# A change to a kernel

A Trainium2 kernel in raw Bass. Each change is traced through the code before it is run; then its result is given, and at the end why.

## The inputs

From the reference program:

~~~python
kernel_name = 'mk_xattn_seq_d1_seqx_r2_659d9c'
~~~

The reference program's inputs, by name, type and shape:

~~~text
x: float32 [4, 2048, 640]
ctx_2048: float32 [4, 128, 1024]
fside_Bx4x4_0: float32 [4, 4, 4]
L0_xattn_w_q: float32 [640, 640]
L0_xattn_w_k: float32 [1024, 640]
L0_xattn_w_v: float32 [1024, 640]
L0_xattn_w_k_ip: float32 [1024, 640]
L0_xattn_w_v_ip: float32 [1024, 640]
L0_xattn_w_out: float32 [640, 640]
L0_xattn_b_out: float32 [640]
~~~

## The kernel

This version passes the check below. Parts that the changes do not touch are left out, as marked.

~~~python
from contextlib import ExitStack
import numpy as np
import concourse.bass as bass
from concourse import mybir
F32 = mybir.dt.float32
F32R = mybir.dt.float32r
ALU = mybir.AluOpType
ACT = mybir.ActivationFunctionType
AX_X = mybir.AxisListType.X
P = 128
B, S, D, C = 4, 2048, 640, 1024
HEADS, DH = 20, 32
KEYS, TEXT, IP = 128, 120, 8
BOXES = 4
W = 512
J = P // DH
G = HEADS // J
RT = W // P
TILES = B * S // W
TPB = S // W
CK = C // P
NEG = -10000.0
SCALE = float(DH) ** -0.5
STACK = 3 * DH + 1
IPROWS = 3 * J * IP
TURNED = IPROWS + J
GRID_W, GRID_H = 64, 32
assert GRID_W * GRID_H == S
def wait(engine, sem, value):
    if isinstance(value, int) and value <= 0:
        return
    engine.wait_ge(sem, value)
def snap(engine, value):
    return value if isinstance(value, int) else engine.snap(value)
def xattn_kernel(nc, xT, ctxT, boxes, gx, gy, ident, wq, wk, wv, wkip, wvip, wo, bo, outT):
    def scratch(name, shape, dt):
        return nc.dram_tensor(name, shape, dt, kind="Internal").ap()
# ... lines 38 to 40 left out
    vip_hi_d = scratch("vip_hi_d", (B, IP, D), F32)
    vip_lo_d = scratch("vip_lo_d", (B, IP, D), F32)
    with ExitStack() as ctx:
        def sb(name, shape, dt=F32, where=None):
            return (where or ctx).enter_context(nc.sbuf_tensor(name, shape, dt))
        def sem(name):
            return ctx.enter_context(nc.semaphore(name))
        wq_hi = sb("wq_hi", [P, G, D], F32R)
        wq_lo = sb("wq_lo", [P, G, D], F32R)
        wo_hi = sb("wo_hi", [P, G, D], F32R)
        wo_lo = sb("wo_lo", [P, G, D], F32R)
        bias = sb("bias", [P, G])
        idn = sb("idn", [P, P])
        mask = sb("mask", [P, TILES * RT, IP])
        x_sb = sb("x_sb", [P, 2 * G * W])
        x_loaded = [sem(f"x_loaded{k}") for k in range(G)]
# ... lines 57 to 59 left out
        attention(nc, ctx, sb, sem, xT, x_sb, x_loaded, outT, wq_hi, wq_lo, wo_hi, wo_lo, bias, idn, mask,
                  kt_hi_d, kt_lo_d, v_d, vip_hi_d, vip_lo_d)
def keys_and_values(nc, ctx, sb, sem, xT, x_sb, x_loaded, ctxT, boxes, gx, gy, ident, wq, wk, wv, wkip, wvip, wo, bo,
                    wq_hi, wq_lo, wo_hi, wo_lo, bias, idn, mask,
                    kt_hi_d, kt_lo_d, v_d, vip_hi_d, vip_lo_d):
    HALF = D // 2
    BANKS = 8
    ALL_TEXT = B * TEXT
    with ExitStack() as temp:
        ctx_sb = sb("ctx_sb", [P, CK, B * KEYS], F32, temp)
        w_a = sb("w_a", [P, CK, D], F32, temp)
        w_b = sb("w_b", [P, CK, D], F32, temp)
        w_c = sb("w_c", [P, CK, D], F32, temp)
        w_raw = sb("w_raw", [P, G, D], F32, temp)
        kt_hi = sb("kt_hi", [P, G, B * KEYS], F32R, temp)
        kt_lo = sb("kt_lo", [P, G, B * KEYS], F32R, temp)
        v_sb = sb("v_sb", [TEXT, B, D], F32, temp)
        vip_hi = sb("vip_hi", [B * IP, D], F32R, temp)
        vip_lo = sb("vip_lo", [B * IP, D], F32R, temp)
        box = sb("box", [P, B, BOXES * 4], F32, temp)
        grid_x = sb("grid_x", [P, 1], F32, temp)
        grid_y = sb("grid_y", [P, B * BOXES, S // P], F32, temp)
        inside = sb("inside", [P, B, S // P, BOXES], F32, temp)
        test_x = sb("test_x", [P, B, BOXES, 2], F32, temp)
        test_y = sb("test_y", [P, 2, S // P], F32, temp)
        anybox = sb("anybox", [P, B, S // P], F32, temp)
        bank = [temp.enter_context(nc.psum_tensor(f"kv_bank{i}", [P, W], F32)) for i in range(BANKS)]
        raw_loaded = [sem("wq_loaded"), sem("wo_loaded")]
        small_loaded = sem("small_loaded")
        chunk_loaded = [sem(f"chunk_loaded{k}") for k in range(CK)]
        w_loaded = {n: sem(f"{n}_loaded") for n in ("wkip", "wv", "wvip")}
        text_used = sem("text_used")
        group_mm = sem("kv_group_mm")
        group_read = sem("kv_group_read")
        group_lo = sem("kv_group_lo")
        raw_hi = sem("raw_hi")
        raw_lo = sem("raw_lo")
        mask_step = sem("mask_step")
        stored = sem("kv_stored")
        K_BANKS, V_BANKS, IP_BANKS = G, 2 * B, 2
        FILLS = K_BANKS + V_BANKS + IP_BANKS
        with nc.Block() as block:
            @block.sync
            def _(sp):
                for k in range(CK):
                    rows = slice(k * P, (k + 1) * P)
                    sp.dma_start(ctx_sb[:, k, :], ctxT[rows, :]).then_inc(chunk_loaded[k], 16)
                    sp.dma_start(w_a[:, k, :], wk[rows, :]).then_inc(chunk_loaded[k], 16)
                sp.dma_start(w_b[:, :, :], wkip.rearrange("(k p) n -> p k n", p=P)).then_inc(w_loaded["wkip"], 16)
                sp.dma_start(w_c[:, :, :], wv.rearrange("(k p) n -> p k n", p=P)).then_inc(w_loaded["wv"], 16)
                sp.dma_start(w_raw[:, :, :], wq.rearrange("(k p) n -> p k n", p=P)).then_inc(raw_loaded[0], 16)
                sp.dma_start(idn[:, :], ident).then_inc(small_loaded, 16)
                sp.dma_start(bias[:, :], bo.rearrange("(p g) -> p g", g=G)).then_inc(small_loaded, 16)
                sp.dma_start(grid_x[:, :], gx).then_inc(small_loaded, 16)
                sp.dma_start(grid_y[:, :, :], gy).then_inc(small_loaded, 16)
                sp.dma_start(box[:, :, :].rearrange("p b n -> p (b n)"),
                             boxes.to_broadcast([P, B * BOXES * 4])).then_inc(small_loaded, 16)
                sp.wait_ge(text_used, 1)
                sp.dma_start(w_a[:, :, :], wvip.rearrange("(k p) n -> p k n", p=P)).then_inc(w_loaded["wvip"], 16)
                sp.wait_ge(raw_hi, 1)
                sp.wait_ge(raw_lo, 1)
                sp.dma_start(w_raw[:, :, :], wo.rearrange("(k p) n -> p k n", p=P)).then_inc(raw_loaded[1], 16)
                for k in range(G):
                    sp.dma_start(x_sb[:, k * W:(k + 1) * W], xT[k * P:(k + 1) * P, 0:W]).then_inc(x_loaded[k], 16)
                sp.wait_ge(group_read, K_BANKS)
                sp.dma_start(kt_hi_d, kt_hi[:, :, :].bitcast(F32)).then_inc(stored, 16)
                sp.wait_ge(group_lo, K_BANKS)
                sp.dma_start(kt_lo_d, kt_lo[:, :, :].bitcast(F32)).then_inc(stored, 16)
                sp.wait_ge(group_read, K_BANKS + V_BANKS)
                sp.dma_start(v_d.rearrange("b p n -> p b n"), v_sb[:, :, :]).then_inc(stored, 16)
                sp.wait_ge(group_read, FILLS)
                sp.dma_start(vip_hi_d.rearrange("b k n -> (b k) n"), vip_hi[:, :].bitcast(F32)).then_inc(stored, 16)
                sp.wait_ge(group_lo, K_BANKS + IP_BANKS)
                sp.dma_start(vip_lo_d.rearrange("b k n -> (b k) n"), vip_lo[:, :].bitcast(F32)).then_inc(stored, 16)
                sp.wait_ge(stored, 5 * 16)
            @block.tensor
            def _(pe):
                for k in range(CK):
                    pe.wait_ge(chunk_loaded[k], 2 * 16)
                    for g in range(G):
                        last = nc.tensor.matmul(bank[g][:, 0:ALL_TEXT], w_a[:, k, g * P:(g + 1) * P],
                                                ctx_sb[:, k, 0:ALL_TEXT], start=k == 0, stop=k == CK - 1)
                last.then_inc(text_used, 1)
                pe.wait_ge(w_loaded["wkip"], 16)
                for g in range(G):
                    for k in range(CK):
                        last = nc.tensor.matmul(bank[g][:, ALL_TEXT:], w_b[:, k, g * P:(g + 1) * P],
                                                ctx_sb[:, k, ALL_TEXT:], start=k == 0, stop=k == CK - 1)
                    last.then_inc(group_mm, 1)
                pe.wait_ge(w_loaded["wv"], 16)
                for n in range(K_BANKS, FILLS):
                    if n >= BANKS:
                        pe.wait_ge(group_read, n - BANKS + 1)
                        pe.wait_ge(group_lo, min(n - BANKS + 1, K_BANKS))
                    half = (n - K_BANKS) % 2
                    if n < K_BANKS + V_BANKS:
                        b = (n - K_BANKS) // 2
                        for k in range(CK):
                            last = nc.tensor.matmul(bank[n % BANKS][0:TEXT, 0:HALF], ctx_sb[:, k, b * TEXT:(b + 1) * TEXT],
                                                    w_c[:, k, half * HALF:(half + 1) * HALF],
                                                    start=k == 0, stop=k == CK - 1)
                    else:
                        pe.wait_ge(w_loaded["wvip"], 16)
                        for k in range(CK):
                            last = nc.tensor.matmul(bank[n % BANKS][0:B * IP, 0:HALF], ctx_sb[:, k, ALL_TEXT:],
                                                    w_a[:, k, half * HALF:(half + 1) * HALF],
                                                    start=k == 0, stop=k == CK - 1)
                    last.then_inc(group_mm, 1)
            @block.scalar
            def _(act):
                def split_raw(i, hi):
                    act.wait_ge(raw_loaded[i], 16)
                    nc.scalar.activation(hi[:, :, :], w_raw[:, :, :], ACT.Copy).then_inc(raw_hi, 1)
                for g in range(G):
                    act.wait_ge(group_mm, g + 1)
                    nc.scalar.activation(kt_hi[:, g, :], bank[g][:, :], ACT.Copy).then_inc(group_read, 1)
                split_raw(0, wq_hi)
                for n in range(K_BANKS, FILLS):
                    act.wait_ge(group_mm, n + 1)
                    half = (n - K_BANKS) % 2
                    part = slice(half * HALF, (half + 1) * HALF)
                    if n < K_BANKS + V_BANKS:
                        nc.scalar.activation(v_sb[:, (n - K_BANKS) // 2, part], bank[n % BANKS][0:TEXT, 0:HALF],
                                             ACT.Copy).then_inc(group_read, 1)
                    else:
                        nc.scalar.activation(vip_hi[:, part], bank[n % BANKS][0:B * IP, 0:HALF],
                                             ACT.Copy).then_inc(group_read, 1)
                    if n == K_BANKS + 1:
                        split_raw(1, wo_hi)
            @block.vector
            def _(dve):
                steps = 0
                def step(instruction):
                    nonlocal steps
                    steps += 1
                    instruction.then_inc(mask_step, 1)
                    dve.wait_ge(mask_step, steps)
                dve.wait_ge(small_loaded, 5 * 16)
                bv = box[:, :, :].rearrange("p b (m c) -> p b m c", m=BOXES)
                nc.vector.tensor_scalar(test_x[:, :, :, 0], bv[:, :, :, 0], grid_x[:, 0:1], None, ALU.is_le)
                step(nc.vector.tensor_scalar(test_x[:, :, :, 1], bv[:, :, :, 2], grid_x[:, 0:1], None, ALU.is_ge))
                step(nc.vector.tensor_tensor(test_x[:, :, :, 0], test_x[:, :, :, 0], test_x[:, :, :, 1], ALU.mult))
                for b in range(B):
                    for m in range(BOXES):
                        nc.vector.tensor_scalar(test_y[:, 0, :], grid_y[:, 0, :], bv[:, b, m, 1:2],
                                                test_x[:, b, m, 0:1], ALU.is_ge, ALU.mult)
                        step(nc.vector.tensor_scalar(test_y[:, 1, :], grid_y[:, 0, :], bv[:, b, m, 3:4],
                                                     None, ALU.is_le))
                        step(nc.vector.tensor_tensor(inside[:, b, :, m], test_y[:, 0, :], test_y[:, 1, :],
                                                     ALU.mult))
                step(nc.vector.tensor_reduce(anybox[:, :, :], inside[:, :, :, :], AX_X, ALU.max))
                rows = mask[:, :, :].rearrange("p (b r) k -> p b r k", b=B)
                for m in range(BOXES):
                    nc.vector.tensor_scalar(rows[:, :, :, m], anybox[:, :, :], NEG, None, ALU.mult)
                step(nc.vector.tensor_scalar(rows[:, :, :, BOXES:IP], inside[:, :, :, :], -NEG, NEG,
                                             ALU.mult, ALU.add))
                for g in range(G):
                    dve.wait_ge(group_read, g + 1)
                    nc.vector.tensor_tensor(kt_lo[:, g, :], bank[g][:, :], kt_hi[:, g, :].bitcast(F32),
                                            ALU.subtract).then_inc(group_lo, 1)
                for i, (hi, lo) in enumerate(((wq_hi, wq_lo), (wo_hi, wo_lo))):
                    dve.wait_ge(raw_loaded[i], 16)
                    dve.wait_ge(raw_hi, i + 1)
                    nc.vector.tensor_tensor(lo[:, :, :], w_raw[:, :, :], hi[:, :, :].bitcast(F32),
                                            ALU.subtract).then_inc(raw_lo, 1)
                for half in range(2):
                    n = K_BANKS + V_BANKS + half
                    dve.wait_ge(group_read, n + 1)
                    part = slice(half * HALF, (half + 1) * HALF)
                    nc.vector.tensor_tensor(vip_lo[:, part], bank[n % BANKS][0:B * IP, 0:HALF],
                                            vip_hi[:, part].bitcast(F32), ALU.subtract).then_inc(group_lo, 1)
def attention(nc, ctx, sb, sem, xT, x_sb, x_loaded, outT, wq_hi, wq_lo, wo_hi, wo_lo, bias, idn, mask,
              kt_hi_d, kt_lo_d, v_d, vip_hi_d, vip_lo_d):
    out_sb = sb("out_sb", [P, 2, W])
    x_hi = sb("x_hi", [P, G, W], F32R)
    x_lo = sb("x_lo", [P, G, W], F32R)
    q_hi = sb("q_hi", [P, 2, W], F32R)
# ... lines 237 to 257 left out
    v_sb = sb("v_now", [TEXT, D])
    vst = sb("vst", [IPROWS, G, P], F32R)
    def psum(name):
        return ctx.enter_context(nc.psum_tensor(name, [P, W], F32))
    q_bank = psum("q_bank")
    a_bank = [psum(f"a_bank{i}") for i in range(2)]
    s_bank = ctx.enter_context(nc.psum_tensor("s_bank", [P, 2, W], F32))
# ... lines 265 to 275 left out
    ipv_mm, turned, out_mm, x_used = sem("ipv_mm"), sem("turned"), sem("out_mm"), sem("x_used")
    q_hi_done, exp_done, rows_copied = sem("q_hi_done"), sem("exp_done"), sem("rows_copied")
    ln_done, rough_done = sem("ln_done"), sem("rough_done")
    ip_exp_done, att_hi_done, x_hi_done = sem("ip_exp_done"), sem("att_hi_done"), sem("x_hi_done")
# ... lines 280 to 285 left out
    ip_p_done, att_lo_done, x_lo_done = sem("ip_p_done"), sem("att_lo_done"), sem("x_lo_done")
    UNITS = TILES * G
    CLEARED = 7
    KB_DMAS, KST_DMAS, V_DMAS, VST_DMAS = 3 * J, 3, 1, 3 * J
    def earlier(t, g, lag):
        return (t, g - lag) if g >= lag else (t - 1, g - lag + G)
    def no_more(count):
        return min(count, UNITS) if isinstance(count, int) else count
    def stores_before(t, m):
        return t * len(range(m % 2, G, 2)) + m // 2
    def x_slot(t, k):
        return (t % 2) * (G * W) + k * W
    def runs(t, g):
        return not isinstance(t, int) or 0 <= t < TILES
    def has_next(t):
        return not isinstance(t, int) or t < TILES - 1
    def batches(t):
        return t // TPB + 1
    def over_tiles(engine, iteration):
        iteration(0)
        with engine.Fori(1, TILES) as t:
            iteration(t)
        iteration(TILES)
    with nc.Block() as block:
        @block.sync
        def _(sp):
            def load_x(t, k):
                column = snap(sp, t * W)
                slot = snap(sp, x_slot(t, k))
                wait(sp, out_done, G * (t - 2) + k + 1)
                sp.dma_start(x_sb[:, bass.ds(slot, W)],
                             xT[k * P:(k + 1) * P, bass.ds(column, W)]).then_inc(x_loaded[k], 16)
            def store(t, m):
                column = snap(sp, t * W)
                sp.wait_ge(out_done, G * t + m + 1)
                sp.dma_start(outT[m * P:(m + 1) * P, bass.ds(column, W)],
                             out_sb[:, m % 2, :]).then_inc(out_stored[m % 2], 16)
            def load_kb(b):
                wait(sp, bound_mm, RT * G * TPB * b)
                for j in range(J):
                    rows = slice(j, P, J)
                    sp.dma_start(kb[rows, :, j * TEXT:(j + 1) * TEXT].bitcast(F32),
                                 kt_hi_d[rows, :, bass.ds(b * TEXT, TEXT)]).then_inc(kb_loaded, 16)
                    at = J * TEXT + j * IP
                    sp.dma_start(kb[rows, :, at:at + IP].bitcast(F32),
                                 kt_hi_d[rows, :, bass.ds(B * TEXT + b * IP, IP)]).then_inc(kb_loaded, 16)
                    sp.dma_start(kb_lo[rows, :, j * IP:(j + 1) * IP].bitcast(F32),
                                 kt_lo_d[rows, :, bass.ds(B * TEXT + b * IP, IP)]).then_inc(kb_loaded, 16)
            def load_kst(b):
                wait(sp, score_mm, 2 * G * TPB * b)
                for i, src in enumerate((kt_hi_d, kt_hi_d, kt_lo_d)):
                    sp.dma_start(kst[i * DH:(i + 1) * DH, :, :, :].bitcast(F32).rearrange("r j g n -> r (j g) n"),
                                 src[:, :, bass.ds(b * TEXT, TEXT)]).then_inc(kst_loaded, 16)
            def load_v(b):
                wait(sp, pv_mm, G * TPB * b)
                sp.dma_start(v_sb[:, :], v_d[b, :, :]).then_inc(v_loaded, 16)
            def load_vst(b):
                wait(sp, ipv_mm, G * TPB * b)
# ... lines 344 to 349 left out
            def iteration(t, batch=None):
                front = runs(t, 0)
                for g in range(G):
                    if g == 0 and batch is not None:
                        load_kb(batch)
                    if g == 2 and batch is not None:
                        load_kst(batch)
                    if g == 3 and batch is not None:
                        load_v(batch)
                    if front:
                        for i, (src, made) in enumerate(((q_hi, q_hi_done), (q_lo, q_lo_done), (q_hi, q_hi_done))):
                            if i < 2:
                                sp.wait_ge(made, G * t + g + 1)
                            sp.dma_start(stack[i * DH:(i + 1) * DH, g, :, :].bitcast(F32), src[:, g % 2, :].bitcast(F32)
                                         ).then_inc(q_stacked[g], 16)
                    if g == 3 and batch is not None:
                        load_vst(batch)
                    if g == 3:
                        for m in range(G):
                            if runs(t - 1, 0):
                                store(t - 1, m)
                            if front and has_next(t):
                                load_x(t + 1, m)
                    ta, ga = earlier(t, g, 1)
                    if runs(ta, ga):
                        sp.wait_ge(rows_copied, G * t + g)
                        sp.dma_start(stack[3 * DH:STACK, ga, :, :].bitcast(F32),
                                     by_row[IPROWS:TURNED, :].bitcast(F32)).then_inc(m_stacked[ga], 16)
# ... lines 378 to 391 left out
        def _(pe):
# ... lines 393 to 449 left out
            def ip_values(t, g):
                pe.wait_ge(sums_read, G * t + g + 1)
                pe.wait_ge(rows_copied, G * t + g + 3)
                if g == 0:
                    pe.wait_ge(vst_loaded, 16 * VST_DMAS * batches(t))
                nc.tensor.matmul(l_bank[:, :], vst[:, g, :], by_row[0:IPROWS, :], start=True, stop=True
                                 ).then_inc(ipv_mm, 1)
            def turn(t, g):
# ... lines 458 to 467 left out
                for rt in range(RT):
                    last = nc.tensor.transpose(t_bank[0:TURNED, rt * P:(rt + 1) * P], by_query[:, rt, :],
                                               idn[:, :])
                last.then_inc(turned, 1)
            def output(t):
                for m in range(G):
# ... lines 474 to 481 left out
                    for k in range(G):
# ... lines 483 to 487 left out
                        last = nc.tensor.matmul(bank[:, :], wo_hi[:, k, cols], att_hi[:, k, :],
                                                start=False, stop=k == G - 1)
                    last.then_inc(out_mm, 1)
            def iteration(t):
                for g in range(G):
                    now, a, s, c = (t, g), earlier(t, g, 1), earlier(t, g, 3), earlier(t, g, 4)
                    if runs(*s):
                        score(*s, 0)
                    if runs(*now):
                        project(*now, 0)
                        project(*now, 1)
                    if runs(*a):
                        bound(*a, 0)
                        bound(*a, 1)
                    if runs(*now):
                        project(*now, 2)
                    if runs(*s):
                        score(*s, 1)
                    if runs(*now):
                        project(*now, 3)
                    if runs(*c):
                        ip_values(*c)
                    if runs(*a):
                        bound(*a, 2)
                    if runs(*now):
                        project(*now, 4)
                    if runs(*a):
                        bound(*a, 3)
                    if g == 3 and runs(t - 1, 0):
                        output(t - 1)
                    if runs(*s):
                        values(*s)
                    if runs(*a) or runs(*s):
                        turn(t, g)
            over_tiles(pe, iteration)
        @block.scalar
        def _(act):
            def exps(t, g, pair):
                u = G * t + g
                act.wait_ge(score_mm, 2 * u + pair + 1)
                wait(act, pv_mm, u)
                nc.scalar.activation(probs[:, 2 * pair:2 * pair + 2, :], s_bank[0:TEXT, :, :], ACT.Exp,
                                     scale=SCALE).then_inc(exp_done, 1)
            def copy_rows(t, g):
                u = G * t + g
                act.wait_ge(turned, u)
                wait(act, ipv_mm, u - 3)
                tp, gp = earlier(t, g, 2)
                if runs(tp, gp):
                    act.wait_ge(m_stacked[gp], 16 * (tp + 1))
                nc.scalar.activation(by_row[:, :], t_bank[0:TURNED, :], ACT.Copy).then_inc(rows_copied, 1)
            def att_high(t, g):
                act.wait_ge(att_done, G * t + g + 1)
                wait(act, out_mm, G * t)
                nc.scalar.activation(att_hi[:, g, :], att[:, :], ACT.Copy).then_inc(att_hi_done, 1)
            def q_high(t, g):
                u = G * t + g
                act.wait_ge(q_mm, u + 1)
                lag = 1 if g == 0 else 2
                wait(act, bound_mm, RT * (u - lag + 1))
                tp, gp = earlier(t, g, lag)
                if runs(tp, gp):
                    act.wait_ge(q_stacked[gp], 3 * 16 * (tp + 1))
                nc.scalar.activation(q_hi[:, g % 2, :], q_bank[:, :], ACT.Copy).then_inc(q_hi_done, 1)
            def rough_reciprocal(t, g):
                u = G * t + g
                act.wait_ge(pv_mm, u + 1)
                wait(act, refined, u)
                nc.scalar.activation(rough[:, :], l_bank[:, :], ACT.Ln).then_inc(ln_done, 1)
                act.wait_ge(ln_done, u + 1)
                nc.scalar.activation(rough[:, :], rough[:, :], ACT.Exp, scale=-1.0).then_inc(rough_done, 1)
            def ip_exps(t, g):
                u = G * t + g
                act.wait_ge(ip_sub_done, u + 1)
                wait(act, ip_norm_done, u)
                nc.scalar.activation(ip_e[:, :, :], ip_x[:, :, :], ACT.Exp).then_inc(ip_exp_done, 1)
            def x_high(t, k):
                slot = snap(act, x_slot(t, k))
                act.wait_ge(x_loaded[k], 16 * (t + 1))
                if k < G - 1:
                    wait(act, x_used, (G - 1) * (t - 1) + k + 1)
                else:
                    wait(act, q_mm, G * t)
                nc.scalar.activation(x_hi[:, k, :], x_sb[:, bass.ds(slot, W)], ACT.Copy).then_inc(x_hi_done, 1)
            def iteration(t):
                for g in range(G):
                    now, a, s, c = (t, g), earlier(t, g, 1), earlier(t, g, 3), earlier(t, g, 4)
                    split = g == G - 1 and has_next(t)
                    if runs(*s):
                        exps(*s, 0)
                    if split:
                        x_high(t + 1, 0)
                    if runs(*s):
                        exps(*s, 1)
                    if split:
                        x_high(t + 1, 1)
                    if runs(*c):
                        att_high(*c)
                    if split:
                        x_high(t + 1, 2)
                        x_high(t + 1, 3)
                    if runs(*now):
                        q_high(*now)
                    if split:
                        x_high(t + 1, 4)
                    if runs(*s):
                        rough_reciprocal(*s)
                    if runs(*a) or runs(*s):
                        copy_rows(t, g)
                    if runs(*a):
                        ip_exps(*a)
            nc.scalar.preload_act_table_set("natural_log_exp_and_others")
            for k in range(G):
                x_high(0, k)
            iteration(0)
            with act.Fori(1, TILES - 1) as t:
                iteration(t)
            iteration(TILES - 1)
            iteration(TILES)
        @block.vector
        def _(dve):
            def read_bound(t, g, rt):
                u = G * t + g
                bank = a_bank[rt % 2]
                dve.wait_ge(bound_mm, RT * u + rt + 1)
                if rt == 0:
                    wait(dve, turned, u)
                    wait(dve, ip_sub_done, u)
                nc.vector.tensor_reduce(by_query[:, rt, IPROWS:TURNED],
                                        bank[:, 0:J * TEXT].rearrange("p (j n) -> p j n", j=J), AX_X, ALU.max,
# ... lines 618 to 623 left out
            def ip_sums(t, g):
                u = G * t + g
                dve.wait_ge(ip_exp_done, u + 1)
                wait(dve, ip_rec_done, u)
                nc.vector.tensor_reduce(ip_sum[:, :], ip_e[:, :, :], AX_X, ALU.add).then_inc(ip_sum_done, 1)
                wait(dve, ip_norm_done, u)
                dve.wait_ge(ip_sum_done, u + 1)
                nc.vector.reciprocal(ip_rec[:, :], ip_sum[:, :]).then_inc(ip_rec_done, 1)
            def scale_values(t, g):
                u = G * t + g
                dve.wait_ge(rough_done, u + 1)
                wait(dve, att_lo_done, u)
                nc.vector.tensor_tensor(att[:, :], l_bank[:, :], rough[:, :], ALU.mult).then_inc(sums_read, 1)
                dve.wait_ge(sums_read, u + 1)
                nc.vector.scalar_tensor_tensor(att[:, :], att[:, :], 2.0, rough[:, :], ALU.subtract, ALU.mult,
                                               reverse0=True).then_inc(refined, 1)
                dve.wait_ge(refined, u + 1)
                nc.vector.tensor_tensor(att[:, :], pv_bank[:, :], att[:, :], ALU.mult).then_inc(scaled_done, 1)
            def add_ip(t, g):
                u = G * t + g
                dve.wait_ge(ipv_mm, u + 1)
                dve.wait_ge(scaled_done, u + 1)
                nc.vector.tensor_tensor(att[:, :], l_bank[:, :], att[:, :], ALU.add).then_inc(att_done, 1)
            def ip_shift(t, g):
                u = G * t + g
                dve.wait_ge(bound_read, RT * (u + 1))
                nc.vector.tensor_reduce(ip_max[:, :], ip_s[:, :, :], AX_X, ALU.max).then_inc(ip_max_done, 1)
                wait(dve, ip_exp_done, u)
                dve.wait_ge(ip_max_done, u + 1)
                nc.vector.tensor_tensor(ip_x[:, :, :], ip_s[:, :, :],
                                        ip_max[:, :].unsqueeze(2).to_broadcast([P, RT * J, IP]),
                                        ALU.subtract).then_inc(ip_sub_done, 1)
            def q_low(t, g):
                u = G * t + g
                dve.wait_ge(q_hi_done, u + 1)
                nc.vector.tensor_tensor(q_lo[:, g % 2, :], q_bank[:, :], q_hi[:, g % 2, :].bitcast(F32),
                                        ALU.subtract).then_inc(q_lo_done, 1)
            def finish(t):
                for m in range(G):
                    residual = x_sb[:, bass.ds(snap(dve, x_slot(t, m)), W)]
                    wait(dve, out_stored[m % 2], 16 * stores_before(t, m))
                    dve.wait_ge(out_mm, G * t + m + 1)
                    bank = q_bank if m % 2 else t_bank
                    nc.vector.scalar_tensor_tensor(out_sb[:, m % 2, :], bank[:, :], bias[:, m:m + 1], residual,
                                                   ALU.add, ALU.add).then_inc(out_done, 1)
            def iteration(t):
                for g in range(G):
                    now, a, i, c = (t, g), earlier(t, g, 1), earlier(t, g, 2), earlier(t, g, 4)
                    if runs(*c):
                        scale_values(*c)
                    if runs(*a):
                        read_bound(*a, 0)
                        read_bound(*a, 1)
                    if runs(*i):
                        ip_sums(*i)
                    if runs(*c):
                        add_ip(*c)
                    if runs(*a):
                        read_bound(*a, 2)
                        read_bound(*a, 3)
                        ip_shift(*a)
                    if runs(*now):
                        q_low(*now)
                    if g == 3 and runs(t - 1, 0):
                        finish(t - 1)
            nc.vector.memset(ones[:, :], 1.0).then_inc(cleared, 1)
            nc.vector.memset(by_query[:, :, :], 0.0).then_inc(cleared, 1)
            nc.vector.memset(kst[3 * DH:STACK, :, :, :].bitcast(F32), 1.0).then_inc(cleared, 1)
            over_tiles(dve, iteration)
        @block.gpsimd
        def _(pool):
            def ip_norm(t, g):
                u = G * t + g
                pool.wait_ge(ip_rec_done, u + 1)
                wait(pool, ip_p_done, u)
                nc.gpsimd.tensor_tensor(ip_n[:, :, :].rearrange("p r (j n) -> p (r j) n", j=J), ip_e[:, :, :],
                                        ip_rec[:, :].unsqueeze(2).to_broadcast([P, RT * J, IP]),
                                        ALU.mult).then_inc(ip_norm_done, 1)
            def ip_split(t, g):
                u = G * t + g
                pool.wait_ge(ip_norm_done, u + 1)
                pool.wait_ge(turned, u + 2)
                hi, lo, again = (by_query[:, :, i * J * IP:(i + 1) * J * IP] for i in range(3))
                unit = one[:, :].unsqueeze(2).to_broadcast([P, RT, J * IP])
                nc.gpsimd.tensor_tensor(hi.bitcast(F32R), ip_n[:, :, :], unit, ALU.mult).then_inc(ip_hi_done, 1)
                nc.gpsimd.tensor_tensor(again.bitcast(F32R), ip_n[:, :, :], unit, ALU.mult).then_inc(ip_hi_done, 1)
                pool.wait_ge(ip_hi_done, 2 * (u + 1))
                nc.gpsimd.tensor_tensor(lo.bitcast(F32R), ip_n[:, :, :], hi, ALU.subtract).then_inc(ip_p_done, 1)
            def att_low(t, g):
                pool.wait_ge(att_hi_done, G * t + g + 1)
                nc.gpsimd.tensor_tensor(att_lo[:, g, :], att[:, :], att_hi[:, g, :].bitcast(F32),
                                        ALU.subtract).then_inc(att_lo_done, 1)
            def x_low(t, k):
                place = x_sb[:, bass.ds(snap(pool, x_slot(t, k)), W)]
                pool.wait_ge(x_hi_done, G * t + k + 1)
                nc.gpsimd.tensor_tensor(x_lo[:, k, :], place, x_hi[:, k, :].bitcast(F32),
                                        ALU.subtract).then_inc(x_lo_done, 1)
            def iteration(t):
                for g in range(G):
                    i, s, c = earlier(t, g, 2), earlier(t, g, 3), earlier(t, g, 4)
                    split = g == G - 1 and has_next(t)
                    if runs(*s):
                        ip_split(*s)
                    if split:
                        x_low(t + 1, 0)
                    if runs(*i):
                        ip_norm(*i)
                    if split:
                        x_low(t + 1, 1)
                    if runs(*c):
                        att_low(*c)
                    if split:
                        for k in range(2, G):
                            x_low(t + 1, k)
            nc.gpsimd.memset(kb[:, :, :].bitcast(F32), 0.0).then_inc(cleared, 1)
            nc.gpsimd.memset(kb_lo[:, :, :].bitcast(F32), 0.0).then_inc(cleared, 1)
            nc.gpsimd.memset(vst[:, :, :].bitcast(F32), 0.0).then_inc(cleared, 1)
            nc.gpsimd.memset(one[:, :], 1.0).then_inc(cleared, 1)
            pool.wait_ge(cleared, CLEARED)
            for k in range(G):
                x_low(0, k)
            iteration(0)
            with pool.Fori(1, TILES - 1) as t:
                iteration(t)
            iteration(TILES - 1)
            iteration(TILES)
def kernel(**inputs):
    import concourse.bacc as bacc
    from concourse.bass_utils import run_bass_kernel_spmd
    def a(name):
        return np.asarray(inputs[name])
    def by_feature(w):
        return np.ascontiguousarray(w.reshape(w.shape[0], G, J, DH).transpose(0, 1, 3, 2).reshape(w.shape[0], D))
# ... lines 757 to 777 left out
    args = [nc.dram_tensor(n, v.shape, mybir.dt.from_np(v.dtype), kind="ExternalInput").ap()
            for n, v in arrays.items()]
    args.append(nc.dram_tensor("outT", (D, B * S), F32, kind="ExternalOutput").ap())
# ... lines 781 to 784 left out
~~~

## The check

Each version is built for the chip and then run in the instruction-level simulator with its race detector on. The run must end, and the outputs must be finite and agree with the reference within bounds. A version can fail by a data race, a semaphore race, a deadlock, NaN or inf, wrong values, a read of memory that it has not written, or a refusal by the build. The simulator fills memory that was never written with NaN and refuses most reads of bytes that still belong to an earlier tile.

## Change 1, to the kernel above

~~~diff
--- before.py
+++ after.py
@@ -63,8 +63,10 @@
                     wq_hi, wq_lo, wo_hi, wo_lo, bias, idn, mask,
                     kt_hi_d, kt_lo_d, v_d, vip_hi_d, vip_lo_d):
     HALF = D // 2
-    BANKS = 8
-    ALL_TEXT = B * TEXT
+    ALL_TEXT, ALL_IP = B * TEXT, B * IP
+    V_FILLS = 2 * B
+    G_LEFT = (G + 1) // 2
+    IP_PARTS = (slice(0, G_LEFT * P), slice(G_LEFT * P, D))
     with ExitStack() as temp:
         ctx_sb = sb("ctx_sb", [P, CK, B * KEYS], F32, temp)
         w_a = sb("w_a", [P, CK, D], F32, temp)
@@ -74,8 +76,9 @@
         kt_hi = sb("kt_hi", [P, G, B * KEYS], F32R, temp)
         kt_lo = sb("kt_lo", [P, G, B * KEYS], F32R, temp)
         v_sb = sb("v_sb", [TEXT, B, D], F32, temp)
-        vip_hi = sb("vip_hi", [B * IP, D], F32R, temp)
-        vip_lo = sb("vip_lo", [B * IP, D], F32R, temp)
+        k_ip = sb("k_ip", [2 * ALL_IP, G_LEFT * P], F32, temp)
+        vip_hi = sb("vip_hi", [P, G_LEFT * P], F32R, temp)
+        vip_lo = sb("vip_lo", [P, G_LEFT * P], F32R, temp)
         box = sb("box", [P, B, BOXES * 4], F32, temp)
         grid_x = sb("grid_x", [P, 1], F32, temp)
         grid_y = sb("grid_y", [P, B * BOXES, S // P], F32, temp)
@@ -83,21 +86,26 @@
         test_x = sb("test_x", [P, B, BOXES, 2], F32, temp)
         test_y = sb("test_y", [P, 2, S // P], F32, temp)
         anybox = sb("anybox", [P, B, S // P], F32, temp)
-        bank = [temp.enter_context(nc.psum_tensor(f"kv_bank{i}", [P, W], F32)) for i in range(BANKS)]
+        k_bank = [temp.enter_context(nc.psum_tensor(f"k_bank{g}", [P, W], F32)) for g in range(G)]
+        spare = [temp.enter_context(nc.psum_tensor(f"kv_bank{i}", [P, W], F32)) for i in range(8 - G)]
+        ip_bank, turn_bank = k_bank[1], k_bank[2]
+        v_bank = [*spare, k_bank[0], k_bank[3], k_bank[4], *spare[0:2]]
+        EARLY_FILLS = len(spare) + 1
         raw_loaded = [sem("wq_loaded"), sem("wo_loaded")]
         small_loaded = sem("small_loaded")
         chunk_loaded = [sem(f"chunk_loaded{k}") for k in range(CK)]
         w_loaded = {n: sem(f"{n}_loaded") for n in ("wkip", "wv", "wvip")}
-        text_used = sem("text_used")
-        group_mm = sem("kv_group_mm")
-        group_read = sem("kv_group_read")
-        group_lo = sem("kv_group_lo")
+        key_mm, key_hi, key_lo = sem("key_mm"), sem("key_hi"), sem("key_lo")
+        value_mm, value_read = sem("value_mm"), sem("value_read")
+        ip_mm, k_ip_copied, k_ip_turned = sem("ip_mm"), sem("k_ip_copied"), sem("k_ip_turned")
+        v_ip_hi, v_ip_lo = sem("v_ip_hi"), sem("v_ip_lo")
         raw_hi = sem("raw_hi")
         raw_lo = sem("raw_lo")
         mask_step = sem("mask_step")
         stored = sem("kv_stored")
-        K_BANKS, V_BANKS, IP_BANKS = G, 2 * B, 2
-        FILLS = K_BANKS + V_BANKS + IP_BANKS
+        def turned_groups(bank):
+            both = bank[:, 0:G_LEFT * 2 * ALL_IP].rearrange("p (g h n) -> p g h n", g=G_LEFT, h=2)
+            return both[:, :, 0, :], both[:, 0:G - G_LEFT, 1, :]
         with nc.Block() as block:
             @block.sync
             def _(sp):
@@ -105,86 +113,112 @@
                     rows = slice(k * P, (k + 1) * P)
                     sp.dma_start(ctx_sb[:, k, :], ctxT[rows, :]).then_inc(chunk_loaded[k], 16)
                     sp.dma_start(w_a[:, k, :], wk[rows, :]).then_inc(chunk_loaded[k], 16)
-                sp.dma_start(w_b[:, :, :], wkip.rearrange("(k p) n -> p k n", p=P)).then_inc(w_loaded["wkip"], 16)
                 sp.dma_start(w_c[:, :, :], wv.rearrange("(k p) n -> p k n", p=P)).then_inc(w_loaded["wv"], 16)
-                sp.dma_start(w_raw[:, :, :], wq.rearrange("(k p) n -> p k n", p=P)).then_inc(raw_loaded[0], 16)
                 sp.dma_start(idn[:, :], ident).then_inc(small_loaded, 16)
                 sp.dma_start(bias[:, :], bo.rearrange("(p g) -> p g", g=G)).then_inc(small_loaded, 16)
                 sp.dma_start(grid_x[:, :], gx).then_inc(small_loaded, 16)
                 sp.dma_start(grid_y[:, :, :], gy).then_inc(small_loaded, 16)
                 sp.dma_start(box[:, :, :].rearrange("p b n -> p (b n)"),
                              boxes.to_broadcast([P, B * BOXES * 4])).then_inc(small_loaded, 16)
-                sp.wait_ge(text_used, 1)
+                sp.dma_start(w_raw[:, :, :], wq.rearrange("(k p) n -> p k n", p=P)).then_inc(raw_loaded[0], 16)
+                sp.dma_start(w_b[:, :, :], wkip.rearrange("(k p) n -> p k n", p=P)).then_inc(w_loaded["wkip"], 16)
+                sp.wait_ge(key_mm, G)
                 sp.dma_start(w_a[:, :, :], wvip.rearrange("(k p) n -> p k n", p=P)).then_inc(w_loaded["wvip"], 16)
+                for k in range(G):
+                    sp.dma_start(x_sb[:, k * W:(k + 1) * W], xT[k * P:(k + 1) * P, 0:W]).then_inc(x_loaded[k], 16)
                 sp.wait_ge(raw_hi, 1)
                 sp.wait_ge(raw_lo, 1)
                 sp.dma_start(w_raw[:, :, :], wo.rearrange("(k p) n -> p k n", p=P)).then_inc(raw_loaded[1], 16)
-                for k in range(G):
-                    sp.dma_start(x_sb[:, k * W:(k + 1) * W], xT[k * P:(k + 1) * P, 0:W]).then_inc(x_loaded[k], 16)
-                sp.wait_ge(group_read, K_BANKS)
+                sp.wait_ge(key_hi, G + 2)
                 sp.dma_start(kt_hi_d, kt_hi[:, :, :].bitcast(F32)).then_inc(stored, 16)
-                sp.wait_ge(group_lo, K_BANKS)
+                sp.wait_ge(key_lo, G + 2)
                 sp.dma_start(kt_lo_d, kt_lo[:, :, :].bitcast(F32)).then_inc(stored, 16)
-                sp.wait_ge(group_read, K_BANKS + V_BANKS)
+                for part, sem_made, dst in ((vip_hi, v_ip_hi, vip_hi_d), (vip_lo, v_ip_lo, vip_lo_d)):
+                    sp.wait_ge(sem_made, 1)
+                    for i, cols in enumerate(IP_PARTS):
+                        rows = slice((2 + i) * ALL_IP, (3 + i) * ALL_IP)
+                        sp.dma_start(dst.rearrange("b k n -> (b k) n")[:, cols],
+                                     part[rows, 0:cols.stop - cols.start].bitcast(F32)).then_inc(stored, 16)
+                sp.wait_ge(value_read, V_FILLS)
                 sp.dma_start(v_d.rearrange("b p n -> p b n"), v_sb[:, :, :]).then_inc(stored, 16)
-                sp.wait_ge(group_read, FILLS)
-                sp.dma_start(vip_hi_d.rearrange("b k n -> (b k) n"), vip_hi[:, :].bitcast(F32)).then_inc(stored, 16)
-                sp.wait_ge(group_lo, K_BANKS + IP_BANKS)
-                sp.dma_start(vip_lo_d.rearrange("b k n -> (b k) n"), vip_lo[:, :].bitcast(F32)).then_inc(stored, 16)
-                sp.wait_ge(stored, 5 * 16)
+                sp.wait_ge(stored, 7 * 16)
             @block.tensor
             def _(pe):
+                def value(n):
+                    b, half = n // 2, n % 2
+                    for k in range(CK):
+                        last = nc.tensor.matmul(v_bank[n][0:TEXT, 0:HALF], ctx_sb[:, k, b * TEXT:(b + 1) * TEXT],
+                                                w_c[:, k, half * HALF:(half + 1) * HALF],
+                                                start=k == 0, stop=k == CK - 1)
+                    last.then_inc(value_mm, 1)
                 for k in range(CK):
                     pe.wait_ge(chunk_loaded[k], 2 * 16)
                     for g in range(G):
-                        last = nc.tensor.matmul(bank[g][:, 0:ALL_TEXT], w_a[:, k, g * P:(g + 1) * P],
-                                                ctx_sb[:, k, 0:ALL_TEXT], start=k == 0, stop=k == CK - 1)
-                last.then_inc(text_used, 1)
+                        mm = nc.tensor.matmul(k_bank[g][:, 0:ALL_TEXT], w_a[:, k, g * P:(g + 1) * P],
+                                              ctx_sb[:, k, 0:ALL_TEXT], start=k == 0, stop=k == CK - 1)
+                        if k == CK - 1:
+                            mm.then_inc(key_mm, 1)
+                pe.wait_ge(w_loaded["wv"], 16)
+                for n in range(EARLY_FILLS):
+                    if n == EARLY_FILLS - 1:
+                        pe.wait_ge(key_hi, G)
+                        pe.wait_ge(key_lo, G)
+                    value(n)
                 pe.wait_ge(w_loaded["wkip"], 16)
-                for g in range(G):
-                    for k in range(CK):
-                        last = nc.tensor.matmul(bank[g][:, ALL_TEXT:], w_b[:, k, g * P:(g + 1) * P],
-                                                ctx_sb[:, k, ALL_TEXT:], start=k == 0, stop=k == CK - 1)
-                    last.then_inc(group_mm, 1)
-                pe.wait_ge(w_loaded["wv"], 16)
-                for n in range(K_BANKS, FILLS):
-                    if n >= BANKS:
-                        pe.wait_ge(group_read, n - BANKS + 1)
-                        pe.wait_ge(group_lo, min(n - BANKS + 1, K_BANKS))
-                    half = (n - K_BANKS) % 2
-                    if n < K_BANKS + V_BANKS:
-                        b = (n - K_BANKS) // 2
-                        for k in range(CK):
-                            last = nc.tensor.matmul(bank[n % BANKS][0:TEXT, 0:HALF], ctx_sb[:, k, b * TEXT:(b + 1) * TEXT],
-                                                    w_c[:, k, half * HALF:(half + 1) * HALF],
-                                                    start=k == 0, stop=k == CK - 1)
-                    else:
-                        pe.wait_ge(w_loaded["wvip"], 16)
-                        for k in range(CK):
-                            last = nc.tensor.matmul(bank[n % BANKS][0:B * IP, 0:HALF], ctx_sb[:, k, ALL_TEXT:],
-                                                    w_a[:, k, half * HALF:(half + 1) * HALF],
-                                                    start=k == 0, stop=k == CK - 1)
-                    last.then_inc(group_mm, 1)
+                pe.wait_ge(w_loaded["wvip"], 16)
+                for k in range(CK):
+                    for i, (w, cols) in enumerate((w, cols) for w in (w_b, w_a) for cols in IP_PARTS):
+                        last = nc.tensor.matmul(ip_bank[i * ALL_IP:(i + 1) * ALL_IP, 0:cols.stop - cols.start],
+                                                ctx_sb[:, k, ALL_TEXT:], w[:, k, cols],
+                                                start=k == 0, stop=k == CK - 1)
+                last.then_inc(ip_mm, 1)
+                value(EARLY_FILLS)
+                pe.wait_ge(small_loaded, 5 * 16)
+                pe.wait_ge(k_ip_copied, 1)
+                for g in range(G_LEFT):
+                    sides = 2 if g < G - G_LEFT else 1
+                    last = nc.tensor.transpose(turn_bank[:, g * 2 * ALL_IP:(g * 2 + sides) * ALL_IP],
+                                               k_ip[0:sides * ALL_IP, g * P:(g + 1) * P],
+                                               idn[0:sides * ALL_IP, 0:sides * ALL_IP])
+                last.then_inc(k_ip_turned, 1)
+                for n in range(EARLY_FILLS + 1, V_FILLS):
+                    if n > EARLY_FILLS + 1:
+                        pe.wait_ge(value_read, n - EARLY_FILLS - 1)
+                    value(n)
             @block.scalar
             def _(act):
                 def split_raw(i, hi):
                     act.wait_ge(raw_loaded[i], 16)
                     nc.scalar.activation(hi[:, :, :], w_raw[:, :, :], ACT.Copy).then_inc(raw_hi, 1)
+                nc.scalar.preload_act_table_set("natural_log_exp_and_others")
                 for g in range(G):
-                    act.wait_ge(group_mm, g + 1)
-                    nc.scalar.activation(kt_hi[:, g, :], bank[g][:, :], ACT.Copy).then_inc(group_read, 1)
+                    act.wait_ge(key_mm, g + 1)
+                    nc.scalar.activation(kt_hi[:, g, 0:ALL_TEXT], k_bank[g][:, 0:ALL_TEXT],
+                                         ACT.Copy).then_inc(key_hi, 1)
                 split_raw(0, wq_hi)
-                for n in range(K_BANKS, FILLS):
-                    act.wait_ge(group_mm, n + 1)
-                    half = (n - K_BANKS) % 2
-                    part = slice(half * HALF, (half + 1) * HALF)
-                    if n < K_BANKS + V_BANKS:
-                        nc.scalar.activation(v_sb[:, (n - K_BANKS) // 2, part], bank[n % BANKS][0:TEXT, 0:HALF],
-                                             ACT.Copy).then_inc(group_read, 1)
-                    else:
-                        nc.scalar.activation(vip_hi[:, part], bank[n % BANKS][0:B * IP, 0:HALF],
-                                             ACT.Copy).then_inc(group_read, 1)
-                    if n == K_BANKS + 1:
+                for n in range(V_FILLS):
+                    if n == EARLY_FILLS:
+                        act.wait_ge(ip_mm, 1)
+                        for i in range(2):
+                            width = IP_PARTS[i].stop - IP_PARTS[i].start
+                            rows = slice(i * ALL_IP, (i + 1) * ALL_IP)
+                            copied = nc.scalar.activation(k_ip[rows, 0:width], ip_bank[rows, 0:width], ACT.Copy)
+                        copied.then_inc(k_ip_copied, 1)
+                        for i in (2, 3):
+                            width = IP_PARTS[i - 2].stop - IP_PARTS[i - 2].start
+                            rows = slice(i * ALL_IP, (i + 1) * ALL_IP)
+                            made = nc.scalar.activation(vip_hi[rows, 0:width], ip_bank[rows, 0:width], ACT.Copy)
+                        made.then_inc(v_ip_hi, 1)
+                    act.wait_ge(value_mm, n + 1)
+                    half = n % 2
+                    nc.scalar.activation(v_sb[:, n // 2, half * HALF:(half + 1) * HALF],
+                                         v_bank[n][0:TEXT, 0:HALF], ACT.Copy).then_inc(value_read, 1)
+                    if n == EARLY_FILLS:
+                        act.wait_ge(k_ip_turned, 1)
+                        left, right = turned_groups(turn_bank)
+                        nc.scalar.activation(kt_hi[:, 0:G_LEFT, ALL_TEXT:], left, ACT.Copy).then_inc(key_hi, 1)
+                        nc.scalar.activation(kt_hi[:, G_LEFT:G, ALL_TEXT:], right, ACT.Copy).then_inc(key_hi, 1)
+                    if n == EARLY_FILLS + 1:
                         split_raw(1, wo_hi)
             @block.vector
             def _(dve):
@@ -194,6 +228,11 @@
                     steps += 1
                     instruction.then_inc(mask_step, 1)
                     dve.wait_ge(mask_step, steps)
+                def split_raw(i, hi, lo):
+                    dve.wait_ge(raw_loaded[i], 16)
+                    dve.wait_ge(raw_hi, i + 1)
+                    nc.vector.tensor_tensor(lo[:, :, :], w_raw[:, :, :], hi[:, :, :].bitcast(F32),
+                                            ALU.subtract).then_inc(raw_lo, 1)
                 dve.wait_ge(small_loaded, 5 * 16)
                 bv = box[:, :, :].rearrange("p b (m c) -> p b m c", m=BOXES)
                 nc.vector.tensor_scalar(test_x[:, :, :, 0], bv[:, :, :, 0], grid_x[:, 0:1], None, ALU.is_le)
@@ -214,20 +253,23 @@
                 step(nc.vector.tensor_scalar(rows[:, :, :, BOXES:IP], inside[:, :, :, :], -NEG, NEG,
                                              ALU.mult, ALU.add))
                 for g in range(G):
-                    dve.wait_ge(group_read, g + 1)
-                    nc.vector.tensor_tensor(kt_lo[:, g, :], bank[g][:, :], kt_hi[:, g, :].bitcast(F32),
-                                            ALU.subtract).then_inc(group_lo, 1)
-                for i, (hi, lo) in enumerate(((wq_hi, wq_lo), (wo_hi, wo_lo))):
-                    dve.wait_ge(raw_loaded[i], 16)
-                    dve.wait_ge(raw_hi, i + 1)
-                    nc.vector.tensor_tensor(lo[:, :, :], w_raw[:, :, :], hi[:, :, :].bitcast(F32),
-                                            ALU.subtract).then_inc(raw_lo, 1)
-                for half in range(2):
-                    n = K_BANKS + V_BANKS + half
-                    dve.wait_ge(group_read, n + 1)
-                    part = slice(half * HALF, (half + 1) * HALF)
-                    nc.vector.tensor_tensor(vip_lo[:, part], bank[n % BANKS][0:B * IP, 0:HALF],
-                                            vip_hi[:, part].bitcast(F32), ALU.subtract).then_inc(group_lo, 1)
+                    dve.wait_ge(key_hi, g + 1)
+                    nc.vector.tensor_tensor(kt_lo[:, g, 0:ALL_TEXT], k_bank[g][:, 0:ALL_TEXT],
+                                            kt_hi[:, g, 0:ALL_TEXT].bitcast(F32), ALU.subtract).then_inc(key_lo, 1)
+                split_raw(0, wq_hi, wq_lo)
+                dve.wait_ge(v_ip_hi, 1)
+                for i in (2, 3):
+                    width = IP_PARTS[i - 2].stop - IP_PARTS[i - 2].start
+                    rows = slice(i * ALL_IP, (i + 1) * ALL_IP)
+                    made = nc.vector.tensor_tensor(vip_lo[rows, 0:width], ip_bank[rows, 0:width],
+                                                   vip_hi[rows, 0:width].bitcast(F32), ALU.subtract)
+                made.then_inc(v_ip_lo, 1)
+                dve.wait_ge(key_hi, G + 2)
+                for groups, turned in zip((slice(0, G_LEFT), slice(G_LEFT, G)), turned_groups(turn_bank)):
+                    nc.vector.tensor_tensor(kt_lo[:, groups, ALL_TEXT:], turned,
+                                            kt_hi[:, groups, ALL_TEXT:].bitcast(F32), ALU.subtract
+                                            ).then_inc(key_lo, 1)
+                split_raw(1, wo_hi, wo_lo)
 def attention(nc, ctx, sb, sem, xT, x_sb, x_loaded, outT, wq_hi, wq_lo, wo_hi, wo_lo, bias, idn, mask,
               kt_hi_d, kt_lo_d, v_d, vip_hi_d, vip_lo_d):
     out_sb = sb("out_sb", [P, 2, W])
@@ -596,7 +638,6 @@
                         copy_rows(t, g)
                     if runs(*a):
                         ip_exps(*a)
-            nc.scalar.preload_act_table_set("natural_log_exp_and_others")
             for k in range(G):
                 x_high(0, k)
             iteration(0)
@@ -686,6 +727,10 @@
                         q_low(*now)
                     if g == 3 and runs(t - 1, 0):
                         finish(t - 1)
+            for k in range(G):
+                dve.wait_ge(x_hi_done, k + 1)
+                nc.vector.tensor_tensor(x_lo[:, k, :], x_sb[:, k * W:(k + 1) * W], x_hi[:, k, :].bitcast(F32),
+                                        ALU.subtract).then_inc(x_lo_done, 1)
             nc.vector.memset(ones[:, :], 1.0).then_inc(cleared, 1)
             nc.vector.memset(by_query[:, :, :], 0.0).then_inc(cleared, 1)
             nc.vector.memset(kst[3 * DH:STACK, :, :, :].bitcast(F32), 1.0).then_inc(cleared, 1)
@@ -740,8 +785,6 @@
             nc.gpsimd.memset(vst[:, :, :].bitcast(F32), 0.0).then_inc(cleared, 1)
             nc.gpsimd.memset(one[:, :], 1.0).then_inc(cleared, 1)
             pool.wait_ge(cleared, CLEARED)
-            for k in range(G):
-                x_low(0, k)
             iteration(0)
             with pool.Fori(1, TILES - 1) as t:
                 iteration(t)
~~~

### Trace

1. Hunks. Constants: G=5, G_LEFT=3, ALL_TEXT=480, ALL_IP=32, HALF=320, V_FILLS=8, EARLY_FILLS=4, IP_PARTS=(0:384, 384:640).
- H1: constants replace BANKS.
- H2: new `k_ip` [64,384]; `vip_hi`, `vip_lo` become [128,384].
- H3: `k_bank[0..4]`, `spare[0..2]`; `ip_bank`=k1, `turn_bank`=k2; `v_bank`=[s0,s1,s2,k0,k3,k4,s0,s1]; new semaphores; `turned_groups`.
- H4: loads reordered, 7 stores; PE order becomes keys, values 0-3, ip matmuls, value 4, transposes, values 5-7; ACT copies rewritten; table preload added.
- H5: DVE `split_raw` helper.
- H6: DVE low parts rewritten.
- H7: preload removed from `attention`.
- H8, H9: the first five `x_low` move from GpSimd to DVE.

2. Counts. `key_mm` 5; `key_hi` 5+2=7=G+2; `key_lo` 7; `value_mm` 8; `value_read` 8; `stored` 1+1+4+1=7 DMAs, 112=`7 * 16`. PSUM: 5+3=8 banks. Every waited value is reachable.

3. Reload of `w_a`. Can `wvip` land while key matmuls read it? `sp.wait_ge(key_mm, G)` needs all five k=7 matmuls. The Trainium skill, "TensorE: Matmul & The Clock Gate", states that matmuls start and end in program order, so earlier reads are over too. `w_raw` reload sits behind `raw_hi` 1 and `raw_lo` 1; both readers are done.

4. Reuse of key banks. At n=3 PE runs `pe.wait_ge(key_hi, G)` and `pe.wait_ge(key_lo, G)`. Could the two extra increments fill the count 5? They follow `k_ip_turned`, which PE raises later, so 5 means the five text copies and five subtracts. This frees k0 (value 3), k1 (ip), k2 (turn), k3 (value 4), k4 (value 5). ACT reading k_bank[g] against DVE on the same bank: `dve.wait_ge(key_hi, g + 1)` puts DVE behind ACT. ACT reads k0 after `key_mm` 1 while PE writes k1..k4, other banks.

5. Reuse of spare banks. n=5: k4, no wait needed. n=6: s0, `value_read >= 6-4-1 = 1`, the copy of fill 0 from s0. n=7: s1, `value_read >= 2`, the copy of fill 1. Only ACT reads the spare banks and only ACT increments `value_read`; both reuses are covered.

6. The ip matmuls. i=0: w_b cols 0:384 into partitions 0:32; i=1: w_b 384:640 into 32:64, width 256; i=2: w_a 0:384 into 64:96; i=3: w_a 384:640 into 96:128. Four groups are open in one bank, each with `start=k == 0`. Does one start clear another's bits? The Trainium skill, "PSUM — Partial Sum Buffer", states that a first matmul clears the bank only over the quadrants it writes, and that groups in different quadrants are independent; different column tiles may share a bank, only different row tiles may not. All four use K=128 from partition 0, one row tile. Trip k=0 overwrites each quadrant, k=4 adds, k=7 adds and stops. Operands: `wkip`, `wvip` waits precede; `ctx_sb` was waited chunk by chunk.

7. Is an output starting at partition 96 legal? The TensorE page lists tile positions at 0/32/64/96, column taken from the output's start partition, which admits i=3. Its warning: the `xbus_sel` table marks quadrant 3 as a hardware bug, "not supported", and the column-only measurement used three tiles, though a 4×4 packing was also measured. `ip_bank[96:128, 0:256]` is the first such operand in the printed code. What the builder does with it the Trainium skill does not say; this stays an open risk, not a finding.

8. Unwritten columns. `k_ip` rows 0:32 get columns 0:384, rows 32:64 get 0:256. Transposes: g=0, sides 2, reads `k_ip[0:64, 0:128]` into turn columns 0:64; g=1 reads `[0:64,128:256]` into 64:128; g=2, sides 1, reads `[0:32, 256:384]` into 128:160. The hole `k_ip[32:64, 256:384]` is never read. `turned_groups` views 192 columns as (g,h,n): left = 0:32, 64:96, 128:160 (groups 0,1,2); right = 32:64, 96:128 (groups 3,4). Columns 160:192 are untouched. Group 3 is w_b columns 384:512 = `k_ip[32:64, 0:128]`, turned at g=0 into 32:64, matching `right[0]`. The layout [feature, (b ip)] equals the old one.

9. Transposes sharing `turn_bank`. Nothing accumulates, the columns are disjoint, fp32 in and out. Contraction is 64, 64, 32 rows, all from partition 0, the same row position. `idn` is covered by `pe.wait_ge(small_loaded, 5 * 16)`, `k_ip` by `k_ip_copied`. That increment rides on the second of two ACT copies; the Trainium skill, "PSUM — Partial Sum Buffer", gives ScalarE and VectorE strict FIFO queues and says attached increments fire on completion. The passing code uses the pair idiom in `step`, but a detector that did not credit the earlier copy would report here; the risk is small.

10. `ip_bank` readers. ACT: `act.wait_ge(ip_mm, 1)`, then four copies. DVE: `dve.wait_ge(v_ip_hi, 1)`, after the last ACT copy, so no two engines meet in k1. `vip_hi` rows 64:96 width 384 and 96:128 width 256 are written, and the subtract and the stores read exactly those: `rows = slice((2 + i) * ALL_IP, ...)`, `0:cols.stop - cols.start`. Each subtract has one PSUM input and one SBUF input on the same partitions. `turn_bank`: ACT after `k_ip_turned`, DVE after `key_hi >= 7`.

11. Deadlock? ACT `split_raw(0)` needs only the wq load. SP: `key_mm` 5, wvip, x loads, `raw_lo` 1 (DVE after its five subtracts, needing `key_hi` and `raw_hi` 1), wo load, then `key_hi` 7. ACT n=4: `ip_mm`, copies, `value_mm` 5 (value(4) follows the ip matmuls without a wait), `k_ip_turned`. ACT n=5: `value_mm` 6, then `raw_loaded[1]`, issued before SP waits on `key_hi` 7. PE n=6,7 need copies 0,1, made early. DVE ends on `raw_hi` 2. No cycle appears.

12. Last writes of `wo_lo`, `wo_hi` are not waited by SP; the old version also left `raw_lo` 2 to the end of the block. Here DVE's final instruction is that subtract; its readers lie in the next `nc.Block()`, in `output`, partly left out.

13. Moved `x_low`. DVE k=0..4 waits `x_hi_done >= k+1`; ACT raised it after `x_loaded[k] >= 16`, so `x_sb[:, k*512:(k+1)*512]` (slot 0) has landed. `x_lo_done` gets 1..5 from DVE, 6 onward from GpSimd. Can GpSimd increment early? `x_low(1,0)` waits `x_hi_done >= 6`; `x_high(1,0)` follows `q_high(0,3)` and, on GpSimd, `ip_split` at g=3, which needs `ip_norm_done` from DVE work queued after the five subtracts. The counts stay ordered. The memsets are delayed; `pool.wait_ge(cleared, CLEARED)` still reaches 7, since `x_high(0,k)` has no positive wait beyond `x_loaded`. `project` is partly left out.

14. Preload. It now precedes Copy-only activations, Copy is in every set, and the set holds Exp and Ln. SBUF growth is 1536 B for `k_ip` less 2×1024 B; a net fall.

15. Weighing. No race, unmet wait or unwritten read follows from the printed lines. Open risks, in the order met: a build refusal of the matmul into `ip_bank[96:128]`, then a detector report on paired copies. The riskiest new access is the four-quadrant accumulation in k1, closed by `pe.wait_ge(key_lo, G)` before it and `act.wait_ge(ip_mm, 1)` after it. The forecast is a pass, with refusal the main alternative.

Verdict before the run: it passes the check (chance of passing: 62 in 100).

### Result

The version passed the check.

## Why change 1 passed

A near version failed with a data race:

~~~text
PsumBankConflict: PSUM bank conflict (core 0): DVE READ(k_bank2) and the earlier Activation READ(k_bank2) both use PSUM bank 2, partitions 0-31, and nothing orders them: the earlier instruction is Activation instruction #17 and engine DVE is only synchronized with Activation instructions through #16.
Prior Instruction I-289 : ACT Activation out=[dt.float32r@kt_hi_set+2016:[[2560, 128], [512, 2], [1, 32]]] in=[dt.float32@k_bank2_set+32:[[512, 128], [64, 2], [1, 32]], 0, 1, 0] func=ActivationFunctionType.Copy  update:S[key_hi]++1
[cut]
~~~

From that version to this one:

~~~diff
--- before.py
+++ after.py
@@ -265,7 +265,6 @@
                                                    vip_hi[rows, 0:width].bitcast(F32), ALU.subtract)
                 made.then_inc(v_ip_lo, 1)
-                for i, (groups, turned) in enumerate(zip((slice(0, G_LEFT), slice(G_LEFT, G)),
-                                                         turned_groups(turn_bank))):
-                    dve.wait_ge(key_hi, G + 1 + i)
+                dve.wait_ge(key_hi, G + 2)
+                for groups, turned in zip((slice(0, G_LEFT), slice(G_LEFT, G)), turned_groups(turn_bank)):
                     nc.vector.tensor_tensor(kt_lo[:, groups, ALL_TEXT:], turned,
                                             kt_hi[:, groups, ALL_TEXT:].bitcast(F32), ALU.subtract
~~~

The tightest place is `turn_bank` (`k_bank[2]`), which ScalarE and VectorE both read after the transposes. After `act.wait_ge(k_ip_turned, 1)` ScalarE makes two copies: `left` raises `key_hi` from 5 to 6, `right` from 6 to 7.

The near version waited `dve.wait_ge(key_hi, G + 1 + i)`. At i=0 that is 6, met by the copy of `left` alone, so the subtract on `left` could read the bank while ScalarE still copied `right`. The message names that copy: I-289 reads `k_bank2_set+32` with `[64, 2], [1, 32]`, columns 32:64 and 96:128, which is `right`, and writes `kt_hi_set+2016` = 3×512+480, group 3 at `ALL_TEXT`. The VectorE access is the i=0 subtract, on columns 0:32, 64:96 and 128:160: the i=1 subtract waits for 7, which I-289 itself raises. The columns are disjoint and both accesses are reads.

The deciding rule comes from the Trainium skill, "PSUM — Partial Sum Buffer": two engines on one bank and quadrant collide, read against read and disjoint columns included. The message agrees with it. Here `dve.wait_ge(key_hi, G + 2)` waits for 7, both copies, before either subtract. `ip_bank` is guarded alike: `v_ip_hi` rides on the last of ScalarE's four copies. A chip run, including the matmul into partitions 96:128: not run.

The trace in hindsight. Step 10 decided it: "`turn_bank`: ACT after `k_ip_turned`, DVE after `key_hi >= 7`", on the count of step 2. Step 15 ranked k1 riskiest; the near version broke in k2. Step 13 is false in "`ip_split` at g=3, which needs `ip_norm_done` from DVE work": GpSimd's own `ip_norm` raises `ip_norm_done`; the link to VectorE is its `pool.wait_ge(ip_rec_done, u + 1)`, so the order holds. The pass settles, for build and simulator only, the output at partition 96 (step 7) and the paired copies (step 9). Step 12 is right only of waits by name: in the new version `sp.wait_ge(value_read, V_FILLS)` counts ScalarE copies queued after the split into `wo_hi`, and in the old one SP's wait for `group_lo` 7 counted VectorE subtracts queued after the one into `wo_lo`, so the new version alone leaves `wo_lo` to the block's end. For that it rested on the block's end and left-out `output`; step 13 left `project` unseen.

To carry over. When a change makes ScalarE and VectorE read one PSUM bank in several instructions each, check that the second engine's wait counts all of the first engine's reads of that bank and quadrant, not only the one whose output it consumes; disjoint columns and read-only access do not make the overlap safe.
